# A change to a kernel

A Trainium2 kernel in raw Bass. Each change is traced through the code before it is run; then its result is given, and at the end why.

## The reference

~~~python
import numpy as np
import jax
import jax.numpy as jnp
def _softmax(x, axis=-1):
    return jax.nn.softmax(x, axis=axis)
def _gelu(x):
    return jax.nn.gelu(x, approximate=True)
def _silu(x):
    return jax.nn.silu(x)
def _sigmoid(x):
    return jax.nn.sigmoid(x)
def _layernorm(x, axis=-1, eps=1e-05):
    m = jnp.mean(x, axis=axis, keepdims=True)
    v = jnp.var(x, axis=axis, keepdims=True)
    return (x - m) / jnp.sqrt(v + eps)
def _scatter_add(tgt, idx, src, axis=0):
    return tgt.at[idx].add(src)
def _segment_sum(src, seg, n):
    return jax.ops.segment_sum(src, seg, n)
kernel_name = 'mk_adj_preln_d1_adj_r2_c8da03'
def setup_inputs(seed: int=0):
    np.random.seed(seed)
    _w = jnp.asarray
    def _rec_inputs():
        import jax
        import jax.numpy as jnp
        _gk = jax.random.key(seed)
        x = -0.006082 + 1.001 * jax.random.normal(jax.random.fold_in(_gk, 1), (8192, 64), jnp.float32)
        _a = jax.random.bernoulli(jax.random.fold_in(_gk, 2), 0.000488281, (8192, 8192))
        adj = _a.astype(jnp.int32)
        return (x, adj)
    x, adj = _rec_inputs()
    def _L0_gnn_setup():
        import jax, jax.numpy as jnp
        import numpy as np
        ALPHA = 0.2
        NEG_INF = -9000000000000000.0
        key = jax.random.key(seed)
        k1, k2, k3, k4 = jax.random.split(key, 4)
        N, F_IN, F_OUT = (512, 64, 64)
        h = jax.random.normal(k1, (N, F_IN), dtype=jnp.float32)
        adj = jax.random.randint(k2, (N, N), 0, 2, dtype=jnp.int32)
        lim_W = 1.414 * np.sqrt(6.0 / (F_IN + F_OUT))
        W = jax.random.uniform(k3, (F_IN, F_OUT), minval=-lim_W, maxval=lim_W, dtype=jnp.float32)
        lim_a = 1.414 * np.sqrt(6.0 / (2 * F_OUT + 1))
        a = jax.random.uniform(k4, (2 * F_OUT, 1), minval=-lim_a, maxval=lim_a, dtype=jnp.float32)
        return {'h': h, 'adj': adj, 'W': W, 'a': a}
    _L0_gnn_all = _L0_gnn_setup()
    _L0_gnn_in = {k: v for k, v in _L0_gnn_all.items() if k in ('W', 'a')}
    del _L0_gnn_all
    return {'x': x, 'adj': adj, 'L0_gnn_W': _L0_gnn_in['W'], 'L0_gnn_a': _L0_gnn_in['a']}
def reference(x, adj, L0_gnn_W, L0_gnn_a):
    import jax
    import jax.numpy as jnp
    def _L0_gnn_ref(h, adj, W, a):
        import jax, jax.numpy as jnp
        import numpy as np
        ALPHA = 0.2
        NEG_INF = -9000000000000000.0
        F_OUT = W.shape[1]
        Wh = h @ W
        a1, a2 = (a[:F_OUT, 0], a[F_OUT:, 0])
        e = (Wh @ a1)[:, None] + (Wh @ a2)[None, :]
        e = jax.nn.leaky_relu(e, negative_slope=ALPHA)
        scores = jnp.where(adj > 0, e, jnp.float32(NEG_INF))
        attention = jax.nn.softmax(scores, axis=1)
        h_prime = attention @ Wh
        return jax.nn.elu(h_prime)
    h = jnp.maximum(_layernorm(x, axis=-1), 0.0)
    x = x + _L0_gnn_ref(h, adj, L0_gnn_W, L0_gnn_a)
    return x
_drawn_inputs = setup_inputs
def setup_inputs(seed=0):
    import zlib
    import numpy as np
    out = dict(_drawn_inputs(seed))
    spreads = {}
    factors = {}
    for name, (base, spread) in spreads.items():
        noise = np.random.default_rng([zlib.crc32(name.encode()), seed]).standard_normal(out[name].shape)
        drawn = base * np.exp(spread * noise) if base else spread * noise
        out[name] = jnp.asarray(drawn.astype(out[name].dtype))
    for name, factor in factors.items():
        out[name] = (out[name] * factor).astype(out[name].dtype)
    return out
~~~

## The kernel

This version passes the check below. Parts that the changes do not touch are left out, as marked.

~~~python
from contextlib import ExitStack
import concourse.bass as bass
from concourse import mybir
ALU = mybir.AluOpType
ACT = mybir.ActivationFunctionType
AX = mybir.AxisListType
F32 = mybir.dt.float32
BF16 = mybir.dt.bfloat16
F16 = mybir.dt.float16
F8 = mybir.dt.float8e4
I32 = mybir.dt.int32
I8 = mybir.dt.int8
U8 = mybir.dt.uint8
P = 128
ALPHA = 0.2
EPS = 1e-5
TOP = 2.0 ** 15
LEAST = 2.0 ** -14
SPLIT = 2.0 ** 11
MASKED = -4.5e16
EDGE = 0xC0
DOWN = 0x40404040
def build_gat(nc, x, adj, W, a, out, s_nodes):
    N, F = x.shape
    FE = F + 1
    FX = F + 3
    FW = FX + 1
    FP = 2 * FE
    JB = N // P
    HB = JB // 2
    NW = JB // 2
    UW = N // 2
    TW = UW
    UT = UW // TW
    RT = 4
    RM = 4
    RC = 4
    KE = 4
    BU = 2 * KE
    NI = JB // KE
    GU = UW // (2 * P)
    NR = 4
    RR = JB // NR
    PR = RR // 2
    HP = PR // 2
    TR = 8
    assert UT == 1 and JB % (2 * NR) == 0 and JB % KE == 0 and 2 * F == P and HP % 2 == 0 and RT == UT * KE
    ctx = ExitStack()
    with ctx:
        def sb(name, shape, dt=F32):
            return ctx.enter_context(nc.sbuf_tensor(name, shape, dt))
        def sem(name):
            return ctx.enter_context(nc.semaphore(name))
# ... lines 54 to 56 left out
        ups, codeT, sign = work[:, 0:2], work[:, 2:6], work[:, 6:8]
        trow = sb("trow", [P, N])
        Wh = sb("Wh", [P, JB, FW])
        V = sb("V", [P, JB, 2 * FP], F16)
        L_LOW, L_SUM, L_BODY = 8 * FE, KE * FE, KE * F
        last_steps = sb("last_steps", [P, 2 * L_LOW + 2 * L_SUM + 3 * L_BODY])
        at = [0]
        def part(size):
            at[0] += size
            return last_steps[:, at[0] - size:at[0]]
        lows = part(L_LOW).rearrange("p (o k s f) -> p o k s f", o=2, k=2, s=2)
        parts = part(L_LOW).rearrange("p (o k s f) -> p o k s f", o=2, k=2, s=2)
        sums = part(L_SUM).rearrange("p (k f) -> p k f", f=FE)
# ... lines 70 to 82 left out
        ident = sb("ident", [P, P])
# ... lines 84 to 86 left out
        WT = sb("WT", [F, P])
# ... lines 88 to 100 left out
        ab = sb("ab", [P, JB])
# ... lines 102 to 107 left out
        psum = ctx.enter_context(nc.psum_tensor("psum", [P, 8, 512], F32))
        unitT = [psum[:, 2 * i:2 * i + 2, :].rearrange("p b w -> p (b w)") for i in range(2)]
        acc = [[psum[:, 4 + 2 * i + b, 0:2 * FP] for b in range(2)] for i in range(2)]
# ... lines 111 to 141 left out
        s_lim = sem("limits_ready")
# ... lines 143 to 155 left out
        s_adj = [sem(f"adj_loaded_{t}") for t in range(RT)]
        s_edge = sem("edge_codes_of_a_tile_written")
        s_sign = sem("signs_written")
        s_code = sem("codes_of_a_unit_written")
        s_T = sem("unit_transposed")
        s_codeT = sem("transposed_unit_copied")
        s_up = sem("ups_written")
        s_mult = sem("unit_multiplied")
        s_acc = [sem(f"sums_of_pair_taken_{i}") for i in range(2)]
        s_low = sem("low_parts_of_sums_copied")
        s_sum2 = sem("sums_of_block_ready")
        s_lone = sem("rows_without_an_edge_found")
        s_fix = sem("rows_without_an_edge_filled")
        s_rden = sem("denominators_inverted")
        s_hp = sem("means_ready")
        s_neg = sem("minus_negative_part_ready")
        s_exp = sem("exp_ready")
        s_pos = sem("positive_part_added")
        s_xg = sem("x_of_body_loaded")
        s_res = sem("result_ready")
        s_out = sem("out_stored")
        s_last = sem("out_of_last_body_stored")
        s_go = sem("unit_begun")
        z_half = sem("second_half_of_the_last_tile_loaded")
        z_edge = sem("edge_codes_of_the_first_half_of_the_last_tile_written")
        z_low = sem("low_parts_of_a_last_block_copied")
        z_step = sem("step_of_a_last_block")
        z_neg = sem("negative_part_of_a_last_block")
        z_exp = sem("exp_of_a_last_block")
        z_res = sem("result_of_a_last_block")
        ONE = 1
        TWO = 2
        adj_v = adj.rearrange("(i k p b) j -> k b i p j", p=P, b=2, k=KE // 2)
        x_i = x.rearrange("(i w p b) f -> i p w b f", p=P, b=2, w=2)
        out_i = out.rearrange("(i w p b) f -> i p w b f", p=P, b=2, w=2)
        def block_and_half(k):
            return k % KE, k // KE
        def pair(c):
            return hT[:, c * P:(c + 1) * P]
        def out_of(r):
            return slice(r * RR, (r + 1) * RR)
        def Y(r, h):
            return Y_last[:, h] if r == NR - 1 else V32[:, out_of(min(r + 2, NR - 1)), h]
        ring = adj_ring[:, :, :].rearrange("p t w -> p (t w)")
        A = ring[:, 0:N]
        probT = ring[:, N:2 * N].bitcast(F32)
        score = flat
        Wh1 = V[:, :, :].rearrange("p j v -> p (j v)").bitcast(F32)[:, 0:JB * FE].rearrange("p (j f) -> p j f", f=FE)
        xt, hpt, negt, rest = xg[:, 0], hp[:, 0, :], neg[:, 0], res[:, 0]
        acc1 = psum[:, 0, 0:FE]
        Q = N // NR
        DSTEPS = 9
        def probT_round(r):
            return probT[:, r * Q:(r + 1) * Q], half[r % 2]
        g_adj = sem("general_adj_loaded")
# ... lines 211 to 223 left out
        def needed(engine):
            engine.wait_ge(s_flag, 1)
            return engine.value_load(flag[0:1, 0:1], min_val=0, max_val=1) != 0
        def all_done(engine):
            engine.wait_ge(s_out, 16 * (NI - 1))
            engine.wait_ge(s_last, 16 * KE)
        def rows(what, w, b):
            return what[bass.ds(w, 1), b].rearrange("o p j -> p (o j)")
# ... lines 232 to 234 left out
        def general_sync(sp):
            with sp.If(needed(sp)):
                all_done(sp)
                sp.sem_inc(g_out, ONE)
                with sp.Fori(0, NW) as w:
                    for b in range(2):
                        sp.wait_ge(g_read, ONE + w * 2 + b)
                        sp.dma_start(A, rows(adj_b, w, b)).then_inc(g_adj, 16)
                        sp.wait_ge(g_res, ONE + w * 2 + b)
                        sp.dma_start(xt, rows(x_b, w, b)).then_inc(g_x, 16)
        def general_scalar(act):
            with act.If(needed(act)):
                all_done(act)
                with act.Fori(0, NW) as w:
                    for b in range(2):
                        i = w * 2 + b
                        act.wait_ge(g_dve, i * DSTEPS + 6)
                        for r in range(NR):
                            nc.scalar.activation(score[:, r * Q:(r + 1) * Q], score[:, r * Q:(r + 1) * Q], ACT.Exp,
                                                 bias=rowmax[:, :]).then_inc(g_prob, 1)
                        for r in (1, 3):
                            act.wait_ge(g_round, i * NR + r + 1)
                            nc.scalar.activation(*probT_round(r), ACT.Copy).then_inc(g_odd, 1)
                        act.wait_ge(g_dve, i * DSTEPS + 9)
                        nc.scalar.activation(negt, negt, ACT.Exp).then_inc(g_neg, 1)
                        act.wait_ge(g_res, ONE + i + 1)
                        act.dma_start(rows(out_b, w, b), rest).then_inc(g_out, 16)
                act.wait_ge(g_out, ONE + 16 * JB)
        def general_vector(dve):
            with dve.If(needed(dve)):
# ... lines 265 to 269 left out
                with dve.Fori(0, NW) as w:
                    for b in range(2):
                        i = w * 2 + b
                        def after(k):
                            dve.wait_ge(g_dve, i * DSTEPS + k)
                        dve.wait_ge(g_adj, i * 16 + 16)
                        nc.vector.tensor_scalar(score, A, 0.0, None, ALU.is_gt).then_inc(g_read, 1)
                        dve.wait_ge(g_read, ONE + i + 1)
                        nc.vector.tensor_scalar(score, score, -1.0, -MASKED, ALU.add, ALU.mult).then_inc(g_dve, 1)
                        after(1)
                        nc.vector.tensor_tensor(score, score, trow[:, :], ALU.add).then_inc(g_dve, 1)
                        after(2)
                        nc.vector.tensor_scalar(score, score, Wh[:, bass.ds(i, 1), 0], None, ALU.subtract)\
# ... lines 283 to 288 left out
                        after(5)
                        nc.vector.tensor_scalar(rowmax[:, :], rowmax[:, :], -1.0, None, ALU.mult).then_inc(g_dve, 1)
                        for r in (0, 2):
                            dve.wait_ge(g_round, i * NR + r + 1)
# ... lines 293 to 295 left out
                        after(7)
                        nc.vector.tensor_scalar(hpt, acc1[:, 0:F], rdent[:, :], None, ALU.mult).then_inc(g_dve, 1)
                        after(8)
                        nc.vector.tensor_scalar(negt, hpt, 0.0, None, ALU.min).then_inc(g_dve, 1)
                        dve.wait_ge(g_neg, i + 1)
                        nc.vector.tensor_scalar(hpt, hpt, 0.0, -1.0, ALU.max, ALU.add).then_inc(g_fin, 1)
                        dve.wait_ge(g_fin, i * 2 + 1)
                        nc.vector.tensor_tensor(hpt, hpt, negt, ALU.add).then_inc(g_fin, 1)
                        dve.wait_ge(g_fin, i * 2 + 2)
                        dve.wait_ge(g_x, i * 16 + 16)
                        dve.wait_ge(g_out, ONE + i * 16)
                        nc.vector.tensor_tensor(rest, hpt, xt, ALU.add).then_inc(g_res, 1)
        def general_tensor(pe):
            with pe.If(needed(pe)):
# ... lines 310 to 333 left out
        with nc.Block() as block:
            @block.sync
            def _(sp):
                xs = x.rearrange("(g p b) f -> p g b f", p=P, b=2)
                with nc.allow_non_contiguous_dma(reason="pairs of rows of x, 512 bytes each"):
                    for r in range(NR):
                        sp.dma_start(xh[:, out_of(r), :].rearrange("p (g b) f -> p g b f", b=2),
                                     xs[:, r * PR:(r + 1) * PR]).then_inc(s_x[r], 16)
                def load(i, k, c):
                    b, h = block_and_half(k)
                    t = b * UT + c
                    col = h * UW + c * TW
                    rows = adj_v[b // 2, b % 2]
                    sp.dma_start(adj_ring[:, t, :], rows[i, :, col:col + TW] if isinstance(i, int) else
                                 rows[bass.ds(i, 1), :, col:col + TW].rearrange("o p j -> p (o j)"))\
                        .then_inc(s_adj[t], 16)
                def load_when_free(i, k, c):
                    sp.wait_ge(s_edge, (i * BU + k) * UT + c - RT + 1)
                    load(i, k, c)
                for k in range(BU):
                    for c in range(UT):
                        if k < KE:
                            load(0, k, c)
                        else:
                            load_when_free(0, k, c)
                with sp.Fori(1, NI - 1) as i:
                    for k in range(BU):
                        for c in range(UT):
                            load_when_free(i, k, c)
                for k in range(BU - 1):
                    load_when_free(NI - 1, k, 0)
                sp.wait_ge(s_edge, NI * BU - RT)
                b, h = block_and_half(BU - 1)
                for n, loaded in enumerate((s_adj[b], z_half)):
                    sp.dma_start(adj_ring[:, b, n * TW // 2:(n + 1) * TW // 2],
                                 adj_v[b // 2, b % 2][NI - 1, :, h * UW + n * TW // 2:h * UW + (n + 1) * TW // 2])\
                        .then_inc(loaded, 16)
                for b in range(KE):
                    sp.wait_ge(z_res, b + 1)
                    sp.dma_start(out_i[NI - 1, :, b // 2, b % 2], res[:, b]).then_inc(s_last, 16)
                general_sync(sp)
                sp.wait_ge(s_last, 16 * KE)
            @block.gpsimd
            def _(pool):
                nc.gpsimd.memset(ident[:, :], 0.0).then_inc(s_id0, 1)
                nc.gpsimd.memset(identb[:, :], 0.0).then_inc(s_id0, 1)
                nc.gpsimd.memset(ones[:, :], 1.0).then_inc(s_const, 1)
                nc.gpsimd.memset(eps[:, :], EPS).then_inc(s_const, 1)
                nc.gpsimd.memset(tot[:, F:FE], float(N)).then_inc(s_const, 1)
                nc.gpsimd.memset(ext[:, 2:3], 0.0).then_inc(s_const, 1)
                nc.gpsimd.memset(Wh[:, :, FX:FW], 1.0).then_inc(s_const, 1)
                pool.wait_ge(s_id0, 2)
                for m in (ident, identb):
                    nc.gpsimd.affine_select(out=m[:, :], in_=m[:, :], compare_op=ALU.not_equal, fill=1.0, base=0,
                                            pattern=[[-1, P]], channel_multiplier=1).then_inc(s_const, 1)
                pool.wait_ge(s_const, 9)
                nc.gpsimd.tensor_scalar(spread_of[:, 0:1], ident[0:3, 0:1], -1.0, None, ALU.mult).then_inc(s_const, 1)
                nc.gpsimd.tensor_scalar(spread_of[:, 1:2], ident[0:3, 0:1], -ALPHA, None, ALU.mult).then_inc(s_const, 1)
                nc.gpsimd.tensor_copy(spread_of[:, 2:4], ident[0:3, 1:3]).then_inc(s_const, 1)
                for b in range(NR):
                    if b:
                        pool.wait_ge(s_xc, b)
                    pool.wait_ge(s_nm, b + 1)
                    nc.gpsimd.tensor_tensor(xh[:, out_of(b)], xh[:, out_of(b)],
                                            stat[:, 1, out_of(b)].unsqueeze(2).to_broadcast([P, RR, F]), ALU.add)\
                        .then_inc(s_xc, 1)
                def x_of(i):
                    pool.dma_start(xg[:, :, :].rearrange("p (w b) f -> p w b f", b=2), x_i[i]).then_inc(s_xg, 16)
                pool.wait_ge(s_lo, 2 * NR)
                x_of(0)
                for i in range(NI - 1):
                    pool.wait_ge(s_res, i + 1)
                    pool.dma_start(out_i[i], res[:, :, :].rearrange("p (w b) f -> p w b f", b=2)).then_inc(s_out, 16)
                    pool.wait_ge(s_pos, i + 1)
                    pool.wait_ge(s_out, 16 * (i + 1))
                    x_of(i + 1)
            @block.scalar
            def _(act):
# ... lines 412 to 420 left out
                def minus_means(b):
                    act.wait_ge(s_sum, b + 1)
                    nc.scalar.activation(stat[:, 1, out_of(b)], stat[:, 0, out_of(b)], ACT.Copy, scale=-1.0 / F)\
                        .then_inc(s_nm, 1)
                def squares(b):
                    act.wait_ge(s_xc, b + 1)
                    nc.scalar.activation(sq[:, out_of(b)], xh[:, out_of(b)], ACT.Square).then_inc(s_sq, 1)
                def copy_hT(b):
                    act.wait_ge(s_hT, b + 1)
                    nc.scalar.activation(hT[:, b * PR * P:(b + 1) * PR * P].rearrange("p (b w) -> p b w", b=2),
                                         hT_ps[b % 2], ACT.Relu).then_inc(s_hTc, 1)
                def deviation(b):
                    act.wait_ge(s_var, b + 1)
                    nc.scalar.activation(stat[:, 3, out_of(b)], stat[:, 2, out_of(b)], ACT.Sqrt, bias=eps[:, :],
                                         scale=1.0 / F).then_inc(s_std, 1)
                def spread(r):
                    act.wait_ge(s_tp, r + 1)
                    nc.scalar.activation(trow[:, r * TR * P:(r + 1) * TR * P].rearrange("p (g q b) -> p g b q", q=P, b=2),
                                         t_ps[r].rearrange("p (g b q) -> p g b q", q=P, b=2), ACT.Copy)\
                        .then_inc(s_trow, 1)
                def high_parts(r):
                    if r == NR - 1:
                        act.wait_ge(s_lo, 2 * r)
                    for h in range(2):
                        act.wait_ge(s_Y, 2 * r + h + 1)
                        nc.scalar.activation(V[:, out_of(r), h * FP:h * FP + FE], Y(r, h), ACT.Copy,
                                             scale=1.0 / SPLIT).then_inc(s_hi, 1)
                def step(i, k):
                    b, h = block_and_half(k % BU)
                    B = (i + k // BU) * KE + b
                    nc.scalar.activation(sign[:, k % 2].bitcast(I8), trow[:, h * UW:(h + 1) * UW], ACT.Sign,
                                         bias=(Wh[:, B, 0:1] if isinstance(B, int) else
                                               Wh[:, bass.ds(B, 1), 0:1].rearrange("p o f -> p (o f)")),
                                         scale=-1.0).then_inc(s_sign, 1)
                def copy_unit(i, k):
                    act.wait_ge(s_mult, i * BU + k + 1)
                    act.wait_ge(s_T, RM + i * BU + k + 1)
                    nc.scalar.copy(codeT[:, k % RC].bitcast(I32), unitT[k % 2].bitcast(I32)).then_inc(s_codeT, 1)
                def copy_lows(i, o):
                    act.wait_ge(s_mult, RC + i * BU + KE + 2 * o + 2)
                    nc.scalar.activation(lows[:, o], acc_pair[o].rearrange("p k (s l f) -> p k s l f", s=2, l=2)[:, :, :, 1],
                                         ACT.Copy, scale=1.0 / SPLIT).then_inc(s_low, 1)
                def negative_part(i):
                    act.wait_ge(s_hp, i + 1)
                    nc.scalar.activation(neg[:, :, :], hp, ACT.Relu, scale=-1.0).then_inc(s_neg, 1)
                    act.wait_ge(s_neg, i + 1)
                    nc.scalar.activation(neg[:, :, :], neg[:, :, :], ACT.Exp, scale=-1.0).then_inc(s_exp, 1)
                minus_means(0)
                minus_means(1)
                squares(0)
                act.wait_ge(s_a, 16)
                nc.scalar.activation(a_ext[:, 0:3:2], a_sb[:, 0:2], ACT.Copy, scale=-1.0).then_inc(s_aext, 1)
                nc.scalar.activation(a_ext[:, 1:2], a_sb[:, 1:2], ACT.Copy).then_inc(s_aext, 1)
                minus_means(2)
                squares(1)
                deviation(0)
                act.wait_ge(s_wp, 1)
                nc.scalar.activation(WT[:, :], psum[0:F, 7, 0:P], ACT.Copy).then_inc(s_wt, 1)
                copy_hT(0)
                minus_means(3)
                squares(2)
                act.wait_ge(s_wp, 2)
                for h in range(2):
                    nc.scalar.activation(Wx[h * F:(h + 1) * F, h * FX:h * FX + 3], psum[h * F:(h + 1) * F, 7, P:P + 3],
                                         ACT.Copy).then_inc(s_wx, 1)
                copy_hT(1)
                deviation(1)
# ... lines 488 to 494 left out
                act.wait_ge(s_norm, 2)
                nc.scalar.activation(ext[0:F, 2:3], norm2[:, :], ACT.Sqrt, scale=float(F)).then_inc(s_sq2, 1)
                nc.scalar.activation(unused[:, 1:2], ones[:, 0:1], ACT.Exp).then_inc(s_table, 1)
                spread(2)
# ... lines 499 to 504 left out
                copy_unit(0, 0)
                act.wait_ge(s_lim, 1)
                t_all = Wh[:, :, 1]
                nc.scalar.activation(uu[:, 0], t_all, ACT.Exp, bias=lim[:, 0:1]).then_inc(s_u, 1)
                nc.scalar.activation(uu[:, 1], t_all, ACT.Exp, bias=lim[:, 1:2], scale=ALPHA).then_inc(s_u, 1)
                act.wait_ge(s_code, TWO + 1)
                step(0, 2)
                spread(4)
# ... lines 513 to 516 left out
                spread(7)
                act.wait_ge(s_code, TWO + 2)
                step(0, 3)
                copy_unit(0, 1)
                copy_unit(0, 2)
                high_parts(2)
                act.wait_ge(s_trow, JB // TR)
                act.wait_ge(s_code, TWO + 3)
                step(0, 4)
                act.wait_ge(s_code, TWO + 4)
                step(0, 5)
                copy_unit(0, 3)
                act.wait_ge(s_code, TWO + 5)
                step(0, 6)
                high_parts(3)
                copy_unit(0, 4)
                copy_unit(0, 5)
                act.wait_ge(s_code, TWO + 6)
                step(0, 7)
                act.wait_ge(s_code, TWO + 7)
                step(0, 8)
                act.wait_ge(s_yy, 1)
                nc.scalar.activation(ab[:, :], yy[:, :], ACT.Exp, scale=1 - ALPHA).then_inc(s_ab, 1)
                nc.scalar.activation(umin[:, :], lim[:, 2:3], ACT.Exp, bias=lim[:, 0:1], scale=-1.0)\
                    .then_inc(s_umin, 1)
                copy_lows(0, 0)
                copy_unit(0, 6)
                copy_unit(0, 7)
                act.wait_ge(s_code, TWO + 8)
                step(0, 9)
                copy_unit(0, 8)
                act.wait_ge(s_code, TWO + 9)
                step(0, 10)
                def body(i, last=False):
                    for k in range(BU):
                        if not (last and k + 1 >= BU):
                            copy_unit(i, k + 1)
                        if k == 0:
                            copy_lows(i - 1, 1)
                        if k == 6 and not last:
                            copy_lows(i, 0)
                        if k == 5 and last:
                            copy_lows_of(0)
                        if not (last and k + 3 >= BU):
                            step(i, k + 3)
                        if k == 2:
                            negative_part(i - 1)
                def copy_lows_of(b):
                    act.wait_ge(s_mult, RC + (NI - 1) * BU + KE + b + 1)
                    nc.scalar.activation(lows[:, b // 2, b % 2],
                                         acc[b // 2][b % 2].rearrange("p (s l f) -> p s l f", s=2, l=2)[:, :, 1],
                                         ACT.Copy, scale=1.0 / SPLIT).then_inc(z_low, 1)
                def exp_of(b):
                    act.wait_ge(z_neg, b + 1)
                    nc.scalar.activation(neg[:, b], neg[:, b], ACT.Exp).then_inc(z_exp, 1)
                with act.Fori(1, NI - 1) as i:
                    body(i)
                body(NI - 1, last=True)
                for b in range(KE):
                    if b:
                        copy_lows_of(b)
                    exp_of(b)
                general_scalar(act)
            @block.vector
            def _(dve):
                dve.sem_inc(s_code, TWO)
                dve.sem_inc(s_acc[0], ONE)
                nc.vector.memset(Wx[0:F, FX:2 * FX], 0.0).then_inc(s_const, 1)
                nc.vector.memset(Wx[F:P, 0:FX], 0.0).then_inc(s_const, 1)
                def row_sums(b):
                    dve.wait_ge(s_x[b], 16)
                    nc.vector.reduce_sum(stat[:, 0, out_of(b)], xh[:, out_of(b)], axis=AX.X).then_inc(s_sum, 1)
                def variance(b):
                    dve.wait_ge(s_sq, b + 1)
                    nc.vector.reduce_sum(stat[:, 2, out_of(b)], sq[:, out_of(b)], axis=AX.X).then_inc(s_var, 1)
                def copy_Wh(b):
                    r = out_of(b)
                    dve.wait_ge(s_std, b + 1)
                    nc.vector.reciprocal(stat[:, 0, r], stat[:, 3, r]).then_inc(s_rstd, 1)
                    dve.wait_ge(s_rstd, b + 1)
                    for i in range(2):
                        r = slice(b * RR + i * 2 * HP, b * RR + (i + 1) * 2 * HP)
                        dve.wait_ge(s_Wh, 2 * b + i + 1)
                        nc.vector.tensor_tensor(Wh[:, r, 0:FX].rearrange("p (b j) f -> p b j f", b=2),
                                                Wh_ps[i][:, :, 0:HP * FX].rearrange("p b (j f) -> p b j f", f=FX),
                                                stat[:, 0, r].rearrange("p (b j) -> p b j", b=2).unsqueeze(3)
                                                .to_broadcast([P, 2, HP, FX]), ALU.mult).then_inc(s_Whc, 1)
                def edges(i, k):
                    dve.wait_ge(s_T, i * BU + k + 1)
                    t = k % KE * UT
                    for c in range(UT):
                        dve.wait_ge(s_adj[t + c], (i * 2 + k // KE) * 16 + 16)
                    nc.vector.tensor_scalar(code[:, k % RM, :], adj_ring[:, t:t + UT, :].rearrange("p t w -> p (t w)"), 0.0,
                                            float(EDGE), ALU.is_gt, ALU.mult).then_inc(s_edge, UT)
                def last_edges():
                    k = BU - 1
                    dve.wait_ge(s_T, NI * BU)
                    for n, loaded, count, written in ((0, s_adj[k % KE], NI * 2 * 16, z_edge), (1, z_half, 16, s_edge)):
                        part = slice(n * UW // 2, (n + 1) * UW // 2)
                        dve.wait_ge(loaded, count)
                        nc.vector.tensor_scalar(code[:, k % RM, part], adj_ring[:, k % KE, part], 0.0, float(EDGE),
                                                ALU.is_gt, ALU.mult).then_inc(written, 1)
                    dve.wait_ge(z_edge, 1)
                def codes(i, k):
                    dve.wait_ge(s_edge, (i * BU + k + 1) * UT)
                    dve.wait_ge(s_sign, i * BU + k + 1)
                    mine = code[:, k % RM].bitcast(I32)
                    nc.vector.scalar_tensor_tensor(out=mine, in0=sign[:, k % 2].bitcast(I32), scalar=DOWN, in1=mine,
                                                   op0=ALU.bitwise_xor, op1=ALU.bitwise_and).then_inc(s_code, 1)
                def find_ups(i, k):
                    dve.wait_ge(s_codeT, TWO + i * BU + k + 1)
                    dve.wait_ge(s_mult, i * BU + k + RC - 1)
                    nc.vector.tensor_scalar(ups[:, k % 2].bitcast(I32), codeT[:, k % RC].bitcast(I32), 1, DOWN,
                                            ALU.logical_shift_right, ALU.bitwise_and).then_inc(s_up, 1)
                def take_sums(i, o):
                    dve.wait_ge(s_low, i * 2 + o + 1)
                    nc.vector.tensor_tensor(parts[:, o], lows[:, o], acc_pair[o].rearrange("p k (s l f) -> p k s l f", s=2, l=2)
                                            [:, :, :, 0], ALU.add).then_inc(s_acc[o], 1)
                    dve.wait_ge(s_acc[o], ONE + i + 1)
                    for k in range(2):
                        B = i * KE + o * 2 + k
                        nc.vector.scalar_tensor_tensor(out=sums[:, o * 2 + k], in0=parts[:, o, k, 1],
                                                       scalar=ab[:, B:B + 1] if isinstance(B, int) else ab[:, bass.ds(B, 1)],
                                                       in1=parts[:, o, k, 0], op0=ALU.mult, op1=ALU.add).then_inc(s_sum2, 1)
                def divide(i):
                    dve.wait_ge(s_sum2, (i + 1) * KE)
                    nc.vector.scalar_tensor_tensor(out=fill[:, :, :], in0=sums[:, :, F:FE].to_broadcast([P, KE, FE]),
                                                   scalar=0.0, in1=tot[:, :].unsqueeze(1).to_broadcast([P, KE, FE]),
                                                   op0=ALU.is_equal, op1=ALU.mult).then_inc(s_lone, 1)
                    dve.wait_ge(s_lone, i + 1)
                    nc.vector.tensor_tensor(sums[:, :, :], sums[:, :, :], fill[:, :, :], ALU.add).then_inc(s_fix, 1)
                    dve.wait_ge(s_fix, i + 1)
                    nc.vector.reciprocal(rden[:, :], sums[:, :, F]).then_inc(s_rden, 1)
                    dve.wait_ge(s_rden, i + 1)
                    nc.vector.tensor_tensor(hp, sums[:, :, 0:F],
                                            rden[:, :].unsqueeze(2).to_broadcast([P, KE, F]), ALU.mult).then_inc(s_hp, 1)
                def result(i):
                    dve.wait_ge(s_xg, i * 16 + 16)
                    dve.wait_ge(s_exp, i + 1)
                    nc.vector.scalar_tensor_tensor(out=hp, in0=hp, scalar=0.0, in1=xg[:, :, :],
                                                   op0=ALU.max, op1=ALU.add).then_inc(s_pos, 1)
                    dve.wait_ge(s_pos, i + 1)
                    nc.vector.scalar_tensor_tensor(out=res[:, :, :], in0=neg[:, :, :], scalar=-1.0, in1=hp,
                                                   op0=ALU.add, op1=ALU.add).then_inc(s_res, 1)
                def products(r):
                    if r == NR - 2:
                        dve.wait_ge(s_lo, 2 * r)
                    for h in range(2):
                        nc.vector.scalar_tensor_tensor(out=Y(r, h), in0=Wh[:, out_of(r), 3:FW], scalar=lim[:, 5:6],
                                                       in1=uu[:, h, out_of(r)].unsqueeze(2).to_broadcast([P, RR, FE]),
                                                       op0=ALU.mult, op1=ALU.mult).then_inc(s_Y, 1)
                def low_parts(r):
                    for h in range(2):
                        o = h * FP
                        dve.wait_ge(s_hi, 2 * r + h + 1)
                        nc.vector.scalar_tensor_tensor(out=V[:, out_of(r), o + FE:o + FP], in0=V[:, out_of(r), o:o + FE],
                                                       scalar=-SPLIT, in1=Y(r, h), op0=ALU.mult, op1=ALU.add)\
                            .then_inc(s_lo, 1)
# ... lines 675 to 681 left out
                dve.wait_ge(s_wt, 1)
                nc.vector.tensor_tensor(WT2[:, :], WT[:, 0:F], WT[:, 0:F], ALU.mult).then_inc(s_norm, 1)
                copy_Wh(0)
                edges(0, 0)
# ... lines 686 to 697 left out
                dve.wait_ge(s_extp, 1)
                nc.vector.tensor_reduce(ext2[:, 0:1], psum[0:3, 7, 0:P], AX.X, ALU.max).then_inc(s_ext, 1)
                dve.wait_ge(s_ext, 2)
                nc.vector.tensor_scalar(extd[:, :], spread_of[:, :], ext2[:, 0:1], None, ALU.mult).then_inc(s_ext, 1)
                edges(0, 3)
                dve.wait_ge(s_extp, 2)
                nc.vector.tensor_copy(lim[:, 0:4], psum[:, 7, P:P + 4]).then_inc(s_lim, 1)
                codes(0, 1)
                dve.wait_ge(s_lim, 1)
                nc.vector.tensor_scalar(lim[:, 4:5], lim[:, 3:4], 1.0, 1.0 / (TOP * SPLIT), ALU.max,
                                        ALU.mult).then_inc(s_lim, 1)
                dve.wait_ge(s_lim, 2)
                nc.vector.reciprocal(lim[:, 5:6], lim[:, 4:5]).then_inc(s_lim, 1)
                edges(0, 4)
                dve.wait_ge(s_lim, 3)
                dve.wait_ge(s_u, 2)
                products(0)
# ... lines 715 to 731 left out
                codes(0, 5)
                edges(0, 7)
                find_ups(0, 3)
                low_parts(3)
                find_ups(0, 4)
                edges(0, 8)
                codes(0, 6)
                find_ups(0, 5)
                edges(0, 9)
                dve.wait_ge(s_lim, 1)
                nc.vector.tensor_scalar(yy[:, :], Wh[:, :, 0], lim[:, 0:1], 0.0, ALU.add, ALU.min).then_inc(s_yy, 1)
                edges(0, 10)
                codes(0, 7)
                codes(0, 8)
                find_ups(0, 6)
                take_sums(0, 0)
                edges(0, 11)
                find_ups(0, 7)
                dve.wait_ge(s_umin, 1)
                nc.vector.tensor_scalar(flag[:, :], umin[:, :], lim[:, 5:6], LEAST * SPLIT, ALU.mult,
                                        ALU.is_lt).then_inc(s_flag, 1)
                dve.wait_ge(s_ab, 1)
                def finish(b):
                    def after(k):
                        dve.wait_ge(z_step, 7 * b + k)
                    B = (NI - 1) * KE + b
                    r = rden[:, b:b + 1]
                    dve.wait_ge(z_low, b + 1)
                    nc.vector.tensor_tensor(parts[:, b // 2, b % 2], lows[:, b // 2, b % 2],
                                            acc[b // 2][b % 2].rearrange("p (s l f) -> p s l f", s=2, l=2)[:, :, 0],
                                            ALU.add).then_inc(z_step, 1)
                    after(1)
                    nc.vector.scalar_tensor_tensor(out=sums[:, b], in0=parts[:, b // 2, b % 2, 1], scalar=ab[:, B:B + 1],
                                                   in1=parts[:, b // 2, b % 2, 0], op0=ALU.mult, op1=ALU.add).then_inc(z_step, 1)
                    after(2)
                    nc.vector.scalar_tensor_tensor(out=fill[:, b], in0=sums[:, b, F:FE].to_broadcast([P, FE]), scalar=0.0,
                                                   in1=tot[:, :], op0=ALU.is_equal, op1=ALU.mult).then_inc(z_step, 1)
                    after(3)
                    nc.vector.tensor_tensor(sums[:, b], sums[:, b], fill[:, b], ALU.add).then_inc(z_step, 1)
                    after(4)
                    nc.vector.reciprocal(r, sums[:, b, F:FE]).then_inc(z_step, 1)
                    after(5)
                    nc.vector.tensor_scalar(neg[:, b], sums[:, b, 0:F], r, 0.0, ALU.mult, ALU.min).then_inc(z_neg, 1)
                    nc.vector.tensor_scalar(hp[:, b], sums[:, b, 0:F], r, 0.0, ALU.mult, ALU.max).then_inc(z_step, 1)
                    after(6)
                    dve.wait_ge(s_xg, NI * 16)
                    nc.vector.tensor_tensor(hp[:, b], hp[:, b], xg[:, b], ALU.add).then_inc(z_step, 1)
                    after(7)
                    dve.wait_ge(z_exp, b + 1)
                    nc.vector.scalar_tensor_tensor(out=res[:, b], in0=neg[:, b], scalar=-1.0, in1=hp[:, b], op0=ALU.add,
                                                   op1=ALU.add).then_inc(z_res, 1)
                FAR, NEAR, CHANGE = 4, 2, 6
                def body(i, lead, start=0, last=False):
                    for k in range(BU):
                        if not (last and k + 1 >= BU):
                            codes(i, k + 1)
                        find_ups(i, k)
                        if k == 1:
                            take_sums(i - 1, 1)
                            divide(i - 1)
                        if k == 4:
                            result(i - 1)
                        if k == 7 and not last:
                            take_sums(i, 0)
                        if last and k == BU - 2:
                            finish(0)
                        if last and k + lead == BU - 1:
                            last_edges()
                        elif k >= start and not (last and k + lead >= BU):
                            edges(i, k + lead)
# ... lines 802 to 811 left out
            def _(pe):
# ... lines 813 to 815 left out
                def transpose_round(b):
                    pe.wait_ge(s_xc, b + 1)
                    if b >= 2:
                        pe.wait_ge(s_hTc, b - 1)
                    for c in range(PR):
                        r = 2 * (b * PR + c)
                        last = nc.tensor.transpose(hT_ps[b % 2][:, c // 4, (c % 4) * P:(c % 4 + 1) * P],
                                                   xh[:, r:r + 2, :].rearrange("p r f -> p (r f)"), ident[:, :])
                    last.then_inc(s_hT, 1)
                def Wh_half_rounds(b):
                    pe.wait_ge(s_hTc, b + 1)
                    for i in range(2):
                        if b:
                            pe.wait_ge(s_Whc, 2 * b + i - 1)
                        for c in range(HP):
                            last = nc.tensor.matmul(Wh_ps[i][:, c // (HP // 2), (c % (HP // 2)) * 2 * FX:
                                                             (c % (HP // 2) + 1) * 2 * FX],
                                                    pair(b * PR + i * HP + c), Wx[:, :], start=True, stop=True)
                        last.then_inc(s_Wh, 1)
                def t_round(r):
                    pe.wait_ge(s_Whc, r + 1 if t_bank[r] < 4 else 2 * NR - 1)
                    pe.wait_ge(s_hTc, NR)
                    before = [q for q in range(r) if t_bank[q] == t_bank[r]]
                    if before:
                        pe.wait_ge(s_trow, before[-1] + 1)
                    for j in range(TR):
                        last = nc.tensor.transpose(t_ps[r][:, j * P:(j + 1) * P],
                                                   Wh[:, r * TR + j, 1:2].to_broadcast([P, P]), ident[:, :])
                    last.then_inc(s_tp, 1)
                def total(g):
                    if g == 0:
                        pe.wait_ge(s_Whc, 2 * NR)
                    for g in range(2 * g, 2 * g + 2):
                        last = nc.tensor.matmul(total_ps.rearrange("p (r f) -> p r f", f=F), ones[:, :],
                                                Wh[:, g * TR:(g + 1) * TR, 3:FX], start=g == 0, stop=g == JB // TR - 1)
                    if g == JB // TR - 1:
                        last.then_inc(s_total, 1)
                def transpose_unit(i, k):
                    pe.wait_ge(s_codeT, i * BU + k + 1)
                    pe.wait_ge(s_code, TWO + i * BU + k + 1)
                    mine = code[:, k % RM].bitcast(BF16)
                    into = unitT[k % 2].bitcast(BF16)
                    for g in range(GU):
                        last = nc.tensor.transpose(into[:, g * P:(g + 1) * P], mine[:, g * P:(g + 1) * P], identb[:, :])
                    last.then_inc(s_T, 1)
                def multiply_unit(i, k, first=False):
                    b, h = block_and_half(k)
                    o = b // 2
                    sums_of = acc[o][b % 2]
                    if h == 0 and b % 2 == 0:
                        pe.wait_ge(s_acc[o], ONE + i)
                    pe.wait_ge(s_up, i * BU + k + 1)
                    up8, down8 = [m.bitcast(F8).rearrange("p (g q b) -> p g b q", q=P, b=2)
                                  for m in (ups[:, k % 2], codeT[:, k % RC])]
                    for j in range(HB):
                        jb = h * HB + j
                        if first and jb % RR == 0:
                            pe.wait_ge(s_lo, 2 * (jb // RR + 1))
                        if j == 0 or first and jb % RR == 0:
                            pe.sem_inc(s_go, 1)
                        nc.tensor.matmul(sums_of[:, 0:FP], up8[:, j // 2, j % 2], V[:, jb, 0:FP],
                                         start=h == 0 and j == 0, stop=False, skip_group_check=True)
                        last = nc.tensor.matmul(sums_of[:, FP:2 * FP], down8[:, j // 2, j % 2], V[:, jb, FP:2 * FP],
                                                start=False, stop=h == 1 and j == HB - 1, skip_group_check=True)
                    last.then_inc(s_mult, 1)
                transpose_round(0)
                pe.wait_ge(s_w, 32)
                nc.tensor.transpose(psum[0:F, 7, 0:P], W2[:, :], ident[:, :]).then_inc(s_wp, 1)
                transpose_round(1)
                pe.wait_ge(s_wt, 1)
                pe.wait_ge(s_aext, 2)
                nc.tensor.matmul(psum[:, 7, P:P + 3], WT[:, :], a_ext[:, :], start=True, stop=True).then_inc(s_wp, 1)
                transpose_round(2)
                pe.wait_ge(s_w2, 32)
                pe.wait_ge(s_wx, 2)
                Wh_half_rounds(0)
                transpose_round(3)
                Wh_half_rounds(1)
                t_round(0)
                t_round(1)
                Wh_half_rounds(2)
                t_round(2)
                t_round(3)
                Wh_half_rounds(3)
                total(0)
                pe.wait_ge(s_ext, 1)
                pe.wait_ge(s_sq2, 1)
                nc.tensor.transpose(psum[0:3, 7, 0:P], ext[:, :], ident[:, :]).then_inc(s_extp, 1)
                pe.wait_ge(s_ext, 3)
                nc.tensor.matmul(psum[:, 7, P:P + 4], ones[0:3, :], extd[:, :], start=True, stop=True)\
                    .then_inc(s_extp, 1)
                pe.wait_ge(s_trow, 3)
                transpose_unit(0, 0)
                t_round(4)
                total(1)
                t_round(5)
                t_round(6)
                total(2)
                t_round(7)
                pe.wait_ge(s_trow, 8)
                transpose_unit(0, 1)
                transpose_unit(0, 2)
                total(3)
                pe.wait_ge(s_trow, JB // TR)
                multiply_unit(0, 0, first=True)
                multiply_unit(0, 1, first=True)
                transpose_unit(0, 3)
                multiply_unit(0, 2, first=True)
                transpose_unit(0, 4)
                transpose_unit(0, 5)
                multiply_unit(0, 3, first=True)
                multiply_unit(0, 4, first=True)
                transpose_unit(0, 6)
                multiply_unit(0, 5, first=True)
                transpose_unit(0, 7)
                transpose_unit(0, 8)
                multiply_unit(0, 6, first=True)
                multiply_unit(0, 7, first=True)
                def body(i, last=False):
                    for k in range(BU):
                        if not (last and k + 1 >= BU):
                            transpose_unit(i, k + 1)
                        multiply_unit(i, k)
                with pe.Fori(1, NI - 1) as i:
                    body(i)
                body(NI - 1, last=True)
                general_tensor(pe)
_INS = ["x", "adj", "L0_gnn_W", "L0_gnn_a"]
def kernel(**inputs):
    import numpy as np
    import concourse.bacc as bacc
    from concourse.bass_utils import run_bass_kernel_spmd
    nc = bacc.Bacc("TRN2", target_bir_lowering=False, num_devices=1)
    arrays, args = {}, []
    for name in _INS:
        v = np.ascontiguousarray(inputs[name])
        arrays[f"in_{name}"] = v
        args.append(nc.dram_tensor(f"in_{name}", v.shape, mybir.dt.from_np(v.dtype), kind="ExternalInput").ap())
    y = nc.dram_tensor("out_y", arrays["in_x"].shape, F32, kind="ExternalOutput").ap()
    s_nodes = nc.dram_tensor("s_nodes", [arrays["in_x"].shape[0]], F32, kind="Internal").ap()
    build_gat(nc, *args, y, s_nodes)
    r = run_bass_kernel_spmd(nc, [arrays], core_ids=[0])
    return r.results[0]["out_y"]
~~~

## The check

Each version is built for the chip and then run in the instruction-level simulator with its race detector on. The run must end, and the outputs must be finite and agree with the reference within bounds. A version can fail by a data race, a semaphore race, a deadlock, NaN or inf, wrong values, a read of memory that it has not written, or a refusal by the build. The simulator fills memory that was never written with NaN and refuses most reads of bytes that still belong to an earlier tile.

## Change 1, to the kernel above

~~~diff
--- before.py
+++ after.py
@@ -180,6 +180,8 @@
         z_edge = sem("edge_codes_of_the_first_half_of_the_last_tile_written")
         z_low = sem("low_parts_of_a_last_block_copied")
         z_step = sem("step_of_a_last_block")
+        z_down = sem("products_of_the_last_downs")
+        z_sum = sem("sums_of_the_last_block_without_low_parts_of_its_ups")
         z_neg = sem("negative_part_of_a_last_block")
         z_exp = sem("exp_of_a_last_block")
         z_res = sem("result_of_a_last_block")
@@ -561,6 +563,10 @@
                             step(i, k + 3)
                         if k == 2:
                             negative_part(i - 1)
+                def copy_lows_of_last(s):
+                    act.wait_ge(*((z_down, 1) if s else (s_mult, RC + NI * BU)))
+                    nc.scalar.activation(lows[:, 1, 1, s], acc[1][1].rearrange("p (s l f) -> p s l f", s=2, l=2)[:, s, 1],
+                                         ACT.Copy, scale=1.0 / SPLIT).then_inc(z_low, 1)
                 def copy_lows_of(b):
                     act.wait_ge(s_mult, RC + (NI - 1) * BU + KE + b + 1)
                     nc.scalar.activation(lows[:, b // 2, b % 2],
@@ -572,10 +578,13 @@
                 with act.Fori(1, NI - 1) as i:
                     body(i)
                 body(NI - 1, last=True)
-                for b in range(KE):
+                for b in range(KE - 1):
                     if b:
                         copy_lows_of(b)
                     exp_of(b)
+                copy_lows_of_last(1)
+                copy_lows_of_last(0)
+                exp_of(KE - 1)
                 general_scalar(act)
             @block.vector
             def _(dve):
@@ -756,13 +765,23 @@
                         dve.wait_ge(z_step, 7 * b + k)
                     B = (NI - 1) * KE + b
                     r = rden[:, b:b + 1]
+                    high = acc[b // 2][b % 2].rearrange("p (s l f) -> p s l f", s=2, l=2)[:, :, 0]
+                    both = parts[:, b // 2, b % 2]
                     dve.wait_ge(z_low, b + 1)
-                    nc.vector.tensor_tensor(parts[:, b // 2, b % 2], lows[:, b // 2, b % 2],
-                                            acc[b // 2][b % 2].rearrange("p (s l f) -> p s l f", s=2, l=2)[:, :, 0],
-                                            ALU.add).then_inc(z_step, 1)
-                    after(1)
-                    nc.vector.scalar_tensor_tensor(out=sums[:, b], in0=parts[:, b // 2, b % 2, 1], scalar=ab[:, B:B + 1],
-                                                   in1=parts[:, b // 2, b % 2, 0], op0=ALU.mult, op1=ALU.add).then_inc(z_step, 1)
+                    if b < KE - 1:
+                        nc.vector.tensor_tensor(both, lows[:, b // 2, b % 2], high, ALU.add).then_inc(z_step, 1)
+                        after(1)
+                        nc.vector.scalar_tensor_tensor(out=sums[:, b], in0=both[:, 1], scalar=ab[:, B:B + 1], in1=both[:, 0],
+                                                       op0=ALU.mult, op1=ALU.add).then_inc(z_step, 1)
+                    else:
+                        nc.vector.tensor_tensor(both[:, 1], lows[:, 1, 1, 1], high[:, 1], ALU.add).then_inc(z_step, 1)
+                        after(1)
+                        dve.wait_ge(s_mult, RC + NI * BU)
+                        nc.vector.scalar_tensor_tensor(out=both[:, 0], in0=both[:, 1], scalar=ab[:, B:B + 1], in1=high[:, 0],
+                                                       op0=ALU.mult, op1=ALU.add).then_inc(z_sum, 1)
+                        dve.wait_ge(z_sum, 1)
+                        dve.wait_ge(z_low, KE + 1)
+                        nc.vector.tensor_tensor(sums[:, b], both[:, 0], lows[:, 1, 1, 0], ALU.add).then_inc(z_step, 1)
                     after(2)
                     nc.vector.scalar_tensor_tensor(out=fill[:, b], in0=sums[:, b, F:FE].to_broadcast([P, FE]), scalar=0.0,
                                                    in1=tot[:, :], op0=ALU.is_equal, op1=ALU.mult).then_inc(z_step, 1)
@@ -931,11 +950,29 @@
                 transpose_unit(0, 8)
                 multiply_unit(0, 6, first=True)
                 multiply_unit(0, 7, first=True)
+                def multiply_last_unit():
+                    k = BU - 1
+                    up8, down8 = [m.bitcast(F8).rearrange("p (g q b) -> p g b q", q=P, b=2)
+                                  for m in (ups[:, k % 2], codeT[:, k % RC])]
+                    pe.wait_ge(s_codeT, TWO + NI * BU)
+                    pe.sem_inc(s_go, 1)
+                    for j in range(HB):
+                        last = nc.tensor.matmul(acc[1][1][:, FP:2 * FP], down8[:, j // 2, j % 2], V[:, HB + j, FP:2 * FP],
+                                                start=False, stop=False, skip_group_check=True)
+                    last.then_inc(z_down, 1)
+                    pe.wait_ge(s_up, NI * BU)
+                    for j in range(HB):
+                        last = nc.tensor.matmul(acc[1][1][:, 0:FP], up8[:, j // 2, j % 2], V[:, HB + j, 0:FP],
+                                                start=False, stop=j == HB - 1, skip_group_check=True)
+                    last.then_inc(s_mult, 1)
                 def body(i, last=False):
                     for k in range(BU):
                         if not (last and k + 1 >= BU):
                             transpose_unit(i, k + 1)
-                        multiply_unit(i, k)
+                        if last and k == BU - 1:
+                            multiply_last_unit()
+                        else:
+                            multiply_unit(i, k)
                 with pe.Fori(1, NI - 1) as i:
                     body(i)
                 body(NI - 1, last=True)
~~~

### Trace

1. Hunks in order.
- Semaphores: `z_down` and `z_sum` are added.
- Scalar: `copy_lows_of_last(s)` is added. It reads `acc[1][1]`, writes `lows[:, 1, 1, s]` and increments `z_low`.
- Scalar tail: blocks 0 to 2 keep the old form. Block 3 becomes `copy_lows_of_last(1)`, `copy_lows_of_last(0)`, `exp_of(3)`.
- Vector `finish(b)`: b=3 takes a split path over `both`, `high`, `z_sum`, `s_mult` and `z_low`.
- Tensor: `multiply_last_unit()` replaces `multiply_unit(NI-1, 7)`. All 32 down products come first, then all 32 up products.

2. Constants: N=8192, F=64, FE=65, FP=130, JB=64, HB=32, KE=4, BU=8, NI=16. `acc[1][1]` is `psum[:, 4 + 2 + 1, 0:260]`, which is bank 7 on all 128 partitions. Columns 0:130 hold ups (high 0:65, low 65:130). Columns 130:260 hold downs (high 130:195, low 195:260). All four parts share one 2 KiB bank.

3. Are the operands of the last unit ready? k=7 gives `ups[:, 1]` and `codeT[:, 3]`. The downs wait `s_codeT >= TWO + 128`, the count after the copy of unit 127, which Scalar issues at k=6 of its last body. The ups wait `s_up >= 128`, met by `find_ups(NI-1, 7)`. That call needs `s_mult >= 120 + 7 + 3 = 130 = RC + 126`, which is unit (15, 5) finished; that unit was the previous reader of `ups[:, 1]`. No cycle appears, since the down half needs nothing from the up half.

4. Is the arithmetic of accumulation kept? Bank 7 was opened by `start=h == 0 and j == 0` in unit (15, 3), on its first up product. That clears the bits of the bank, and every later product there has `start=False`. The reordered unit also has `start=False` throughout, so no partial sum is dropped. V rows are `HB + j` = 32..63, the same as `h * HB + j` for h=1. The stop flag moves to the up group; per the Trainium skill's PSUM page, `last_mm` has no observable effect, and the ups were read before without any stop.

5. Semaphore counts. `z_low`: `copy_lows_of(0..2)` gives 3, `copy_lows_of_last(1)` gives 4, `copy_lows_of_last(0)` gives 5. `finish(3)` waits `z_low >= 4` and then `KE + 1` = 5. All increments are on Scalar in FIFO order, so each value names one copy. `z_step` for b=3: the first add makes 22, the `sums` add makes 23, and `after(2)` asks 23. The fused operation goes to `z_sum` and is waited on with 1. `s_mult` reaches `RC + 128` at the last up product, which both new waits ask for. `exp_of(3)` waits `z_neg >= 4`, which needs `z_low` 5, already issued before it on Scalar. No deadlock.

6. Values: the old result is `ab * (hiD + loD) + (hiU + loU)`. The new one forms `both[:, 1] = lows[...1] + high[:, 1]`, then `both[:, 0] = both[:, 1] * ab + high[:, 0]`, then adds `lows[:, 1, 1, 0]`. That is the same sum in another order. Shapes are [128, 65] throughout, and each Vector operation has one PSUM tensor input at most. Legal and correct.

7. Reuse of `lows[:, 1, 1]` and `parts`: could Scalar overwrite lows that `take_sums(NI-2, 1)` still reads? Unit (15, 2) waits `s_acc[1] >= ONE + 15`, incremented by that very read, and `z_down` follows it on PE. That closes the overwrite. `parts[:, 1, 1]` was last read by the operations counted in `s_sum2`, which `divide` waits for.

8. Now the bank itself. Scalar executes
`act.wait_ge(*((z_down, 1) if s else (s_mult, RC + NI * BU)))`
and for s=1 reads columns 195:260 of bank 7. After `last.then_inc(z_down, 1)`, PE waits only `s_up >= NI * BU` and then streams 32 products into columns 0:130 of bank 7. Does anything keep that read away from those writes? PE does not wait on `z_low` or on any other signal from this Scalar copy. The copy does not wait for the final `s_mult`. `find_ups(15, 7)` sits on Vector before `finish(1..3)`, so `s_up` is 128 well before block 3 is finished and does not hold PE until after the read.

The columns are disjoint, but the PSUM page says that a collision is judged by bank and quadrant: a TensorE write against a ScalarE read at disjoint columns raises `PSUM_COLLISION` and spoils the read. The bytes are safe; the bank is not.

9. Can the two really meet in time? Scalar reaches the copy after `exp_of(2)`, which is unit (15, 6) finished, one low copy, about six small Vector operations and an exp: roughly 2 µs. The down half takes 32 products of 130 columns, about 32 × 56 ns = 1.8 µs, and the up half takes the same again, from 1.8 to 3.6 µs. The copy thus falls inside the up half. The split exists to produce this overlap.

10. The same applies on Vector. `nc.vector.tensor_tensor(both[:, 1], lows[:, 1, 1, 1], high[:, 1], ALU.add)` comes after `z_low >= 4` only, so it reads columns 130:195 of bank 7 before the wait on the final `s_mult`. The up products may still be running there too.

11. A third pair: after `s_mult` reaches `RC + 128`, Scalar's `copy_lows_of_last(0)` reads columns 65:130 while Vector's fused operation reads columns 0:65. Both are released by one increment, and `z_low >= 5` is waited on only after the Vector read was issued. The page counts ScalarE-read with VectorE-read on one bank as a collision as well. The former path put the Scalar copy before the Vector read through `z_low`.

12. Do the other printed paths tolerate such sharing? `copy_lows_of(b)` waits for the bank's last unit, and `take_sums` waits for `s_low`. The printed accumulator evacuations each have a bank to themselves, so passing code gives no evidence that this overlap is accepted. The omitted lines do not bear on bank 7 at this point of the kernel.

13. Weighing: data flow, counts, operand legality and reuse all hold. The fault met first would be PE writing ups into bank 7 while Scalar reads the downs' low part, followed by the Vector read and the Scalar/Vector pair. The forecast is a PSUM bank conflict, reported as a race. The remaining doubt is whether the detector judges by bytes, in which case the version would pass.

Verdict before the run: it fails with a data race (chance of passing: 27 in 100).

### Result

The version failed with a data race.

~~~text
PsumBankConflict: PSUM bank conflict (core 0): Activation READ(psum) and the earlier PE WRITE(psum) both use PSUM bank 7, partitions 0-31, and nothing orders them: the earlier instruction is PE instruction #10380 and engine Activation is only synchronized with PE instructions through #10348.
Prior Instruction I-4004 :  PE Matmult out=[dt.float32@psum_set+3584:[[4096, 128], [1, 130]]] in=[dt.float16@V_set+16380:[[16640, 128], [1, 130]], dt.float8e4@work_set+7937:[[32768, 128], [2, 128]]] start_tensor_calc=False stop_tensor_calc=True tile_size=(128, 128) tile_position=(0, 0)  update:S[unit_multiplied]++1
Current Instruction I-654 : ACT Activation wait:S[products_of_the_last_downs]>=1 out=[dt.float32@last_steps_set+455:[[2328, 128], [1, 65]]] in=[dt.float32@psum_set+3779:[[4096, 128], [1, 65]], 0, 0.00048828125, 0] func=ActivationFunctionType.Copy  update:S[low_parts_of_a_last_block_copied]++1
~~~

## Trying a fix

Step 8 found this: Activation I-654, released by `products_of_the_last_downs`, reads bank 7 with nothing to order it after PE #10380, which writes ups there, Activation being ordered only through #10348. Steps 10 and 11 name two sibling pairs. The last unit's ups need their own bank, one evacuated by Vector alone.

~~~diff
--- before.py
+++ after.py
@@ -109,4 +109,5 @@
         unitT = [psum[:, 2 * i:2 * i + 2, :].rearrange("p b w -> p (b w)") for i in range(2)]
         acc = [[psum[:, 4 + 2 * i + b, 0:2 * FP] for b in range(2)] for i in range(2)]
+        last_ups = psum[:, 0, 0:FP]
         acc_pair = [psum[:, 4 + 2 * i:6 + 2 * i, 0:2 * FP] for i in range(2)]
         total_ps = psum[:, 6, :]
@@ -564,10 +565,6 @@
                         if k == 2:
                             negative_part(i - 1)
-                def copy_lows_of_last(s):
-                    act.wait_ge(*((z_down, 1) if s else (s_mult, RC + NI * BU)))
-                    nc.scalar.activation(lows[:, 1, 1, s], acc[1][1].rearrange("p (s l f) -> p s l f", s=2, l=2)[:, s, 1],
-                                         ACT.Copy, scale=1.0 / SPLIT).then_inc(z_low, 1)
                 def copy_lows_of(b):
-                    act.wait_ge(s_mult, RC + (NI - 1) * BU + KE + b + 1)
+                    act.wait_ge(*((z_down, 1) if b == KE - 1 else (s_mult, RC + (NI - 1) * BU + KE + b + 1)))
                     nc.scalar.activation(lows[:, b // 2, b % 2],
                                          acc[b // 2][b % 2].rearrange("p (s l f) -> p s l f", s=2, l=2)[:, :, 1],
@@ -579,11 +576,8 @@
                     body(i)
                 body(NI - 1, last=True)
-                for b in range(KE - 1):
+                for b in range(KE):
                     if b:
                         copy_lows_of(b)
                     exp_of(b)
-                copy_lows_of_last(1)
-                copy_lows_of_last(0)
-                exp_of(KE - 1)
                 general_scalar(act)
             @block.vector
@@ -769,18 +763,16 @@
                     both = parts[:, b // 2, b % 2]
                     dve.wait_ge(z_low, b + 1)
-                    if b < KE - 1:
-                        nc.vector.tensor_tensor(both, lows[:, b // 2, b % 2], high, ALU.add).then_inc(z_step, 1)
-                        after(1)
-                        nc.vector.scalar_tensor_tensor(out=sums[:, b], in0=both[:, 1], scalar=ab[:, B:B + 1], in1=both[:, 0],
-                                                       op0=ALU.mult, op1=ALU.add).then_inc(z_step, 1)
-                    else:
-                        nc.vector.tensor_tensor(both[:, 1], lows[:, 1, 1, 1], high[:, 1], ALU.add).then_inc(z_step, 1)
-                        after(1)
+                    nc.vector.tensor_tensor(both, lows[:, b // 2, b % 2], high, ALU.add).then_inc(z_step, 1)
+                    after(1)
+                    nc.vector.scalar_tensor_tensor(out=sums[:, b], in0=both[:, 1], scalar=ab[:, B:B + 1], in1=both[:, 0],
+                                                   op0=ALU.mult, op1=ALU.add)\
+                        .then_inc(z_sum if b == KE - 1 else z_step, 1)
+                    if b == KE - 1:
+                        dve.wait_ge(z_sum, 1)
                         dve.wait_ge(s_mult, RC + NI * BU)
-                        nc.vector.scalar_tensor_tensor(out=both[:, 0], in0=both[:, 1], scalar=ab[:, B:B + 1], in1=high[:, 0],
-                                                       op0=ALU.mult, op1=ALU.add).then_inc(z_sum, 1)
-                        dve.wait_ge(z_sum, 1)
-                        dve.wait_ge(z_low, KE + 1)
-                        nc.vector.tensor_tensor(sums[:, b], both[:, 0], lows[:, 1, 1, 0], ALU.add).then_inc(z_step, 1)
+                        nc.vector.scalar_tensor_tensor(out=sums[:, b], in0=last_ups[:, FE:FP], scalar=1.0 / SPLIT,
+                                                       in1=sums[:, b], op0=ALU.mult, op1=ALU.add).then_inc(z_sum, 1)
+                        dve.wait_ge(z_sum, 2)
+                        nc.vector.tensor_tensor(sums[:, b], sums[:, b], last_ups[:, 0:FE], ALU.add).then_inc(z_step, 1)
                     after(2)
                     nc.vector.scalar_tensor_tensor(out=fill[:, b], in0=sums[:, b, F:FE].to_broadcast([P, FE]), scalar=0.0,
@@ -959,10 +951,10 @@
                     for j in range(HB):
                         last = nc.tensor.matmul(acc[1][1][:, FP:2 * FP], down8[:, j // 2, j % 2], V[:, HB + j, FP:2 * FP],
-                                                start=False, stop=False, skip_group_check=True)
+                                                start=False, stop=j == HB - 1, skip_group_check=True)
                     last.then_inc(z_down, 1)
                     pe.wait_ge(s_up, NI * BU)
                     for j in range(HB):
-                        last = nc.tensor.matmul(acc[1][1][:, 0:FP], up8[:, j // 2, j % 2], V[:, HB + j, 0:FP],
-                                                start=False, stop=j == HB - 1, skip_group_check=True)
+                        last = nc.tensor.matmul(last_ups, up8[:, j // 2, j % 2], V[:, HB + j, 0:FP],
+                                                start=j == 0, stop=j == HB - 1, skip_group_check=True)
                     last.then_inc(s_mult, 1)
                 def body(i, last=False):
~~~

Bank 7 is complete at `z_down`; Scalar and then Vector read it while ups enter bank 0. The wait for `TWO + NI * BU` places those writes after the copies of `unitT`, and `start=j == 0` opens a fresh sum. Vector alone reads bank 0, after the final `s_mult`. `z_low` ends at 4, `z_sum` at 2, and `z_step` still gains two before `after(2)`. The new risk is an unprinted user of bank 0, which the general path makes unlikely. Chance of passing: 89 in 100.

The patched version passed the check.

The run reported no unordered pair on bank 7 or bank 0 on the paths it executed; it was not on a chip. It does not show whether the flagged general path, which reuses bank 0, was taken. The waits of `general_tensor` that would hold PE off bank 0 until Vector has read it are among the left-out lines, and that the general path uses this bank says nothing about other unprinted users of it. The patch cures the fault and keeps the overlap, giving up only the Scalar copy beside Vector's final read. "need their own bank" is too strong: a wait would also give order, though not the overlap, and bank 0 could be read by Scalar, then Vector.

## Why change 1 failed

The deciding rule, in the message and on the Trainium skill's PSUM page, is that different engines must be ordered per bank and quadrant, not per address. Before the change, `copy_lows_of(3)` waited for the bank's last product of either kind, and Vector read only after that copy.

A chip would be harmed when the accesses overlap: the page reports `PSUM_COLLISION`, status 1004 and wrong data for colliding readers, disjoint columns included. Whether they overlap in a given run on a chip was not tried, but nothing prevents it.

The trace in hindsight. Step 8 decided it, naming the engine pair, the bank and the missing order. One sentence of step 12 overstates: it says the omitted lines do not bear on bank 7 here, but the call of `finish(3)`, which reads that bank, is not among the printed lines. Recounted: 130 = `RC + 126` in step 3, `z_step` 22 and 23 and `z_low` 4 and 5 in step 5, and the column ranges in step 2 all hold. The result settles the doubt in step 13: the detector goes by bank, not bytes. Step 9's timing is an estimate, and the fault does not need it. The `RC` offset of `s_mult`, the `TWO` offset of `s_codeT`, the first value of `s_acc[1]` and the placing of `finish(1..3)` rest on left-out lines. The further pairs in steps 10 and 11 are not named by the message but follow from the printed waits; the patched version has neither.

To carry over. When an accumulation is split so that one part can be read out early, check whether the remaining matmuls write the same PSUM bank and quadrant with nothing to order them against the read, because disjoint columns do not separate two engines. Check also whether one increment releases two reading engines onto that bank and quadrant with no order between them.
